# A change to a kernel

A Trainium2 kernel in raw Bass. Each change is traced through the code before it is run; then its result is given, and at the end why.

## The inputs

From the reference program:

~~~python
kernel_name = 'mk_adaln_d1_jaxref_r2_8bb737'
~~~

The reference program's inputs, by name, type and shape:

~~~text
L0_attn_x: float32 [8, 1024, 512]
L0_attn_time_decay: float32 [512]
L0_attn_time_first: float32 [512]
L0_attn_time_mix_key: float32 [1, 1, 512]
L0_attn_time_mix_value: float32 [1, 1, 512]
L0_attn_time_mix_receptance: float32 [1, 1, 512]
L0_attn_Wk: float32 [512, 512]
L0_attn_Wv: float32 [512, 512]
L0_attn_Wr: float32 [512, 512]
L0_attn_Wo: float32 [512, 512]
L0_attn_bo: float32 [512]
L0_ffn_w_gate: float32 [1408, 512]
L0_ffn_w_up: float32 [1408, 512]
L0_ffn_w_down: float32 [512, 1408]
L0_c: float32 [8, 512]
L0_wmod: float32 [512, 3072]
~~~

## The kernel

This version passes the check below. Parts that the changes do not touch are left out, as marked.

~~~python
import numpy as np
import concourse.bass as bass
from concourse import mybir
from contextlib import ExitStack
B, S, H, I = 8, 1024, 512, 1408
P = 128
BLOCK = 16
TILES = B * S // P
SEQ = S // P
KC = H // P
IC = I // P
CH = 2 * P
HALF = I // 2
NB, NBH = H // BLOCK, HALF // BLOCK
PIECE = HALF // 2
MODS = 6
EPS = 1e-5
SX, SW = 16.0, 256.0
SQ = 32.0
TIE = 1.0 + 2.0 ** -21
TINY = 1e-12
C0 = float(round(1.1 * 2 ** 22))
CS_ROOT = float(np.float32(np.sqrt(0.19 * 2 ** 22)))
FIRST, LOOPED = 2, 7
def rwkv_swiglu_kernel(nc, x, time_decay, time_first, share_k, share_v, share_r, wk, wv, wr, wo, bo,
                       w_gate, w_up, w_down, c, wmod, out, mod_dram):
    nc.disable_value_cache = True
    F32, F16, BF16 = mybir.dt.float32, mybir.dt.float16, mybir.dt.bfloat16
    ALU = mybir.AluOpType
    ACT = mybir.ActivationFunctionType
    AX = mybir.AxisListType
# ... lines 32 to 34 left out
    with ctx:
        def sb(name, shape, dt):
            return ctx.enter_context(nc.sbuf_tensor(name, shape, dt))
        def sem(name):
            return ctx.enter_context(nc.semaphore(name))
        w_gu = sb("w_gu", [P, KC, 2, 2, I], F16)
        w_dn = sb("w_dn", [P, 2, IC, H], F16)
        w_pr = sb("w_pr", [P, 4, 2, KC, H], F16)
        tab = sb("tab", [P, 5, H], F32)
        a_mod = sb("a_mod", [P, 2, KC, B], F32)
        a_now = sb("a_now", [P, 3, 2, KC, B], F32)
        a_before = sb("a_before", [P, 3, 2, KC, B], F32)
        mixw = sb("mixw", [P, 3, KC], F32)
        decay = sb("decay", [P, KC], F32)
        bonus = sb("bonus", [P, KC], F32)
        id32 = sb("id32", [P, P], F32)
        id16 = sb("id16", [P, P], F16)
        mhalf = sb("mhalf", [P, 1], F32)
        zcol = sb("zcol", [P, 3 * KC], F32)
        xa = sb("xa", [P, 2, H], F32)
# ... lines 55 to 58 left out
        before = sb("before", [P, 3, KC, P + 1], F32)
        ek = sb("ek", [P, 2, CH], F32)
        ekv = sb("ekv", [P, 2, CH], F32)
        th = sb("th", [P, 2, CH], F32)
# ... lines 63 to 66 left out
        x2 = sb("x2", [P, 4, H], F32)
        st2 = sb("st2", [P, 16], F32)
        hx = sb("hx", [P, H], F32)
        hxl = sb("hxl", [P, 2, H], F16)
# ... lines 71 to 73 left out
        sq = sb("sq", [P, HALF], BF16)
        sqx = sb("sqx", [P, H], BF16)
        nq = sb("nq", [P, HALF], F16)
        sg = sb("sg", [P, 2, PIECE], F32)
        h2 = sb("h2", [P, 2, HALF], F32)
        h2l = sb("h2l", [P, 2, 2, HALF], F16)
        h2T = sb("h2T", [P, 2, IC, P], F16)
        amax = sb("amax", [P, 3, NBH], F32)
        inv = sb("inv", [P, 3, NBH], F32)
        sneg = sb("sneg", [P, 3, NBH], F32)
        shi = sb("shi", [P, 3, NBH], BF16)
        slo = sb("slo", [P, 3, NBH], F16)
        bank = [ctx.enter_context(nc.psum_tensor(f"bank{i}", [P, 512], F32)) for i in range(8)]
# ... lines 87 to 93 stand in the diff
        mod_t, mod_v = sem("mod_t"), sem("mod_v")
        mod_out = sem("mod_out")
        pr_in = [sem(f"pr_in{n}") for n in range(4)]
        pr_t, pr_s, pr_v = sem("pr_t"), sem("pr_s"), sem("pr_v")
# ... lines 98 to 104 stand in the diff
        tab_in = sem("tab_in")
        gb_in = sem("gb_in")
        stored = [sem(f"stored{n}") for n in range(4)]
        ln1_v, ln1_p, ln1_s, ln1_t = (sem(n) for n in ("ln1_v", "ln1_p", "ln1_s", "ln1_t"))
# ... lines 109 to 132 left out
        def reg(eng, value):
            if not isinstance(value, int):
                value = eng.to_reg(value)
                apart(eng)
            return value
        def nth(eng, s, turn, k=None):
# ... lines 139 to 161 left out
        def transpose_h2(s, part):
            rows = h2l[:, :, :, :].rearrange("p a h n -> p a (h n)")
            for n in range(8 * part, min(8 * part + 8, 2 * IC)):
                at, k, a = (n % 8) * P, n // 2, n % 2
                last = nc.tensor.transpose(bank16[1 + part][:, at:at + P], rows[:, a, k * P:(k + 1) * P], id16[:, :])
            last.then_inc(s, 1)
# ... lines 168 to 173 stand in the diff
            if past(later(n, -2)):
                sp.wait_ge(ln1_t, nth(sp, ln1_t, later(n, -2)))
            sp.dma_start(xa[:, n[1] % 2, :], tile_of(xt, n)).then_inc(xa_in[n[1] % 2], 16)
        def ln1_stats(dve, n):
            dve.wait_ge(xa_in[n[1] % 2], came(dve, n, 2))
            if past(later(n, -1)):
                dve.wait_ge(ln1_p, nth(dve, ln1_p, later(n, -1)))
            nc.vector.bn_stats(st1[:, 0:6], xa[:, n[1] % 2, :]).then_inc(ln1_v, 1)
            aggregate(dve, st1, ln1_v, count(ln1_v, n, 1))
        def ln1_factors(pool, n):
            pool.wait_ge(ln1_v, nth(pool, ln1_v, n))
            if past(later(n, -1)):
                pool.wait_ge(ln1_s, nth(pool, ln1_s, later(n, -1)))
            norm_factors(pool, st1, ln1_p, lambda k: count(ln1_p, n, k))
        def ln1_normal(act, n):
            act.wait_ge(ln1_p, nth(act, ln1_p, n))
            nc.scalar.activation(xa[:, n[1] % 2, :], xa[:, n[1] % 2, :], ACT.Identity, scale=st1[:, 9:10],
                                 bias=st1[:, 11:12]).then_inc(ln1_s, 1)
        def ln1_transpose(pe, n):
            pe.wait_ge(ln1_s, nth(pe, ln1_s, n))
            if past(later(n, -1)):
                pe.wait_ge(hT_s, nth(pe, hT_s, later(n, -1)))
            for k in range(KC):
                last = nc.tensor.transpose(ps_t[:, k * P:(k + 1) * P], xa[:, n[1] % 2, k * P:(k + 1) * P], id32[:, :])
            last.then_inc(ln1_t, 1)
        def slot(n):
            return 2 if n[1] % 2 else (n[1] // 2) % 2
        def ln1_last(act, n):
            if past(later(n, -1)):
                act.wait_ge(mix_v, nth(act, mix_v, later(n, -1)))
            if n[1] % SEQ == 0:
                nc.scalar.copy(before[:, :, :, 0:1], zcol[:, :].rearrange("p (m k n) -> p m k n", m=3, n=1)).then_inc(hT_s, 1)
            else:
                act.wait_ge(hT_s, nth(act, hT_s, later(n, -1)))
                nc.scalar.copy(before[:, :, :, 0:1], before[:, :, :, P:P + 1]).then_inc(hT_s, 1)
# ... lines 209 to 215 left out
        def ln1_before(act, n, m):
            act.wait_ge(hT_s, nth(act, hT_s, n, 1))
            ln1_share(act, n, before[:, :, :, 1:P + 1], a_before, m)
        def ln1_now(act, n, m):
            if past(later(n, -1)):
                act.wait_ge(kinl_p, nth(act, kinl_p, later(n, -1), m + 1))
            ln1_share(act, n, now, a_now, m)
# ... lines 223 to 230 left out
        def plain(v):
            return v.rearrange("p (g i j) -> p g i j", j=BLOCK, i=2)
        def plain_scale(v):
            return v.rearrange("p (g i) -> p g i", i=2).unsqueeze(3).to_broadcast([P, v.shape[1] // 2, 2, BLOCK])
        def to_pairs(v):
            return v.rearrange("p (g j i) -> p g i j", j=BLOCK, i=2)
        def paired(v):
            return v.rearrange("p (g j i) -> p g j i", j=BLOCK, i=2)
        def paired_scale(v):
            return v.rearrange("p (g i) -> p g i", i=2).unsqueeze(2).to_broadcast([P, v.shape[1] // 2, BLOCK, 2])
        def quantise(eng, k, src, raw, sq, nb, slot, hi, lo, s, done, tmp=None, grid=None, ready=None, pairs=False, inv_ps=None):
# ... lines 242 to 266 left out
        def square(dst, src):
            return nc.scalar.activation(dst, src, ACT.Square, scale=CS_ROOT)
        def scale_parts(eng, nb, slot, factor, s, done):
            n_, h_, l_ = sneg[:, slot, 0:nb], shi[:, slot, 0:nb], slo[:, slot, 0:nb]
            nc.gpsimd.tensor_scalar(n_, amax[:, slot, 0:nb], -factor / 6.0, -factor * TINY, ALU.mult, ALU.min).then_inc(s, 1)
            eng.wait_ge(s, reg(eng, done(1)))
# ... lines 273 to 281 stand in the diff
        def norm_factors(eng, st, s, done):
            nc.gpsimd.tensor_scalar(st[:, 8:9], st[:, 7:8], EPS, None, ALU.add).then_inc(s, 1)
            eng.wait_ge(s, reg(eng, done(1)))
            nc.gpsimd.tensor_tensor(st[:, 9:10], st[:, 8:9], mhalf[:, :], ALU.pow).then_inc(s, 1)
            eng.wait_ge(s, reg(eng, done(2)))
            nc.gpsimd.tensor_scalar(st[:, 11:12], st[:, 6:7], st[:, 9:10], -1.0, ALU.mult, ALU.mult).then_inc(s, 1)
        stage = mixed[:, :].bitcast(F32)
        wmod_tile = [x2[:, :, :], stage[:, 0:KC * H].rearrange("p (k n) -> p k n", k=KC)]
# ... lines 290 to 361 stand in the diff
                for n, (t, v) in enumerate(((id32, 0.0), (id16, 0.0), (mhalf, -0.5), (zcol, 0.0))):
                    nc.gpsimd.memset(t[:, :], v).then_inc(const_p, 1)
                for n, t in enumerate((id32, id16)):
# ... lines 365 to 452 stand in the diff
                def link(ins):
                    k[0] += 1
                    ins.then_inc(mod_v, 1)
                    dve.wait_ge(mod_v, k[0])
                def modulation(m):
                    to = (0, 1, 2, 4, 3, 5)[m]
                    dve.wait_ge(mod_t, m + 1)
                    row, src = modrow[to], bank[MOD_BANK[m]][0:B, :]
                    if m in (3, 4):
# ... lines 462 to 477 stand in the diff
                                                     mixw[:, m, :].unsqueeze(1).unsqueeze(3).to_broadcast([P, 2, KC, B]), ALU.mult))
# ... lines 479 to 553 stand in the diff
                        last.then_inc(mod_t, 1)
                    if j == MODS:
                        pe.wait_ge(mod_v, ROWS_DONE)
# ... lines 557 to 577 stand in the diff
                def step(g):
                    t, j = g
                    q, n2, n, o = (later(g, k) for k in (6, 2, 1, -1))
# ... lines 581 to 586 stand in the diff
                    if runs(n2) and (j + 2) % SEQ == 0:
                        if past(n):
                            sp.wait_ge(o_v, nth(sp, o_v, n, 1))
                            sp.wait_ge(bias_p, nth(sp, bias_p, n))
# ... lines 591 to 611 left out
                    transposes(1, 5, IC)
                    if runs(n):
                        if runs(g):
                            sp.wait_ge(gu_t, nth(sp, gu_t, g))
# ... lines 616 to 621 stand in the diff
            @block.gpsimd
            def _(pool):
                def low_inputs(n, inputs):
                    at = slot(n) * P
# ... lines 626 to 629 left out
                def step(g):
# ... lines 631 to 643 left out
                    if runs(p3):
                        cp, oc = (p3[1] // 2) % 2, 2 * (p3[1] % 2)
                        pool.wait_ge(rwh_s, nth(pool, rwh_s, p3))
                        nc.gpsimd.tensor_tensor(rw[:, cp, 1, oc:oc + 2, :], th[:, :, :], rw[:, cp, 0, oc:oc + 2, :],
                                                ALU.subtract).then_inc(rwl_p, 1)
                    if runs(q):
# ... lines 650 to 655 stand in the diff
                    if runs(n):
                        pool.wait_ge(xq_v, nth(pool, xq_v, n, 1))
                        scale_parts(pool, NB, 2, SQ, xq_p, lambda k: count(xq_p, n, k))
# ... lines 659 to 689 left out
            def _(act):
# ... lines 691 to 707 left out
                def step(g):
# ... lines 709 to 712 left out
                    if runs(p3):
# ... lines 714 to 717 left out
                        nc.scalar.copy(rw[:, cp, 0, oc:oc + 2, :], th[:, :, :]).then_inc(rwh_s, 1)
                    if runs(g):
# ... lines 720 to 725 stand in the diff
                    if runs(q):
                        ln1_normal(act, q)
# ... lines 728 to 747 left out
                    if runs(n2):
# ... lines 749 to 751 left out
                        nc.scalar.activation(to_pairs(hx[:, :]),
                                             plain(x2[:, n2[1] % 4, :]), ACT.Identity,
                                             scale=st2[:, 9:10], bias=st2[:, 11:12]).then_inc(o_s, 1)
# ... lines 755 to 760 stand in the diff
                def step(g):
                    t, j = g
                    o, n, n2, p4, n5, q = (later(g, k) for k in (-1, 1, 2, 4, 5, 6))
                    attn = ekv[:, :, :].rearrange("p u n -> p (u n)")
# ... lines 765 to 773 left out
                    if runs(o):
# ... lines 775 to 778 left out
                        nc.vector.scalar_tensor_tensor(fin[:, :], ps_o[:, :], 1.0 / (SQ * SW), tab[:, 4, :],
                                                       ALU.mult, ALU.mult).then_inc(fin_v, 1)
                    if runs(g):
                        gated(g, 0)
                    if runs(q):
# ... lines 784 to 789 stand in the diff
                            dve.wait_ge(hT_s, nth(dve, hT_s, n5))
                        dve.wait_ge(h2_v, nth(dve, h2_v, g, 2))
# ... lines 792 to 839 left out
                    if runs(p4):
                        wkv_product(p4)
                        for k in range(2):
# ... lines 843 to 848 stand in the diff
                    dve.wait_ge(sg_s, nth(dve, sg_s, g, i + 1))
                    nc.vector.scalar_tensor_tensor(h2[:, half, at:at + PIECE], bank[2 * (i % 2) + 1][:, 0:PIECE],
                                                   1.0 / (SQ * SW), sg[:, i % 2, :], ALU.mult, ALU.mult).then_inc(h2_v, 1)
# ... lines 852 to 882 left out
            def _(pe):
# ... lines 884 to 904 left out
                def gate_and_up(g, i):
# ... lines 906 to 909 left out
                    for w in range(2):
                        last = products(bank[2 * (i % 2) + w][:, 0:PIECE],
                                        [[xT[:, a, k, :] for a in range(2)] for k in range(KC)],
                                        [[w_gu[:, k, a, w, at:at + PIECE] for a in range(2)] for k in range(KC)])
                    last.then_inc(gu_t, 1)
                def step(g):
                    t, j = g
# ... lines 917 to 922 stand in the diff
                            pe.wait_ge(h2_v, nth(pe, h2_v, later(g, -1)))
                        for i in range(4):
# ... lines 925 to 928 left out
                    if runs(p):
# ... lines 930 to 936 left out
                        for m, dst in enumerate((ps_k, ps_v, ps_r)):
# ... lines 938 to 941 left out
                            for u in range(2):
                                ch = (oc + u) * P
                                last = products(dst[:, u * CH:(u + 1) * CH],
                                                [[w_pr[:, m, a, k, ch:ch + P] for a in range(2)] for k in range(KC)],
                                                [[pair[:, m, a, k] for a in range(2)] for k in range(KC)])
                            last.then_inc(kvr_t, 1)
                    if runs(q):
                        if runs(g):
                            pe.wait_ge(hq_v, nth(pe, hq_v, g, 12))
# ... lines 951 to 956 stand in the diff
                        down(g, 0, 5, 0)
                        down(g, 5, IC, 1)
                def down(g, first, end, part):
# ... lines 960 to 985 left out
    args.append(nc.dram_tensor("mod_dram", (B, 5, H), _mybir.dt.float32, kind="Internal").ap())
# ... lines 987 to 990 left out
~~~

## The check

Each version is built for the chip and then run in the instruction-level simulator with its race detector on. The run must end, and the outputs must be finite and agree with the reference within bounds. A version can fail by a data race, a semaphore race, a deadlock, NaN or inf, wrong values, a read of memory that it has not written, or a refusal by the build. The simulator fills memory that was never written with NaN and refuses most reads of bytes that still belong to an earlier tile. The race detector takes semaphore waits and drains, with what follows from them, as order. Queue order serves between TensorE's matmuls and transposes, except in the row-tile case below; on another engine it does not order a compute instruction's write after an earlier compute instruction's read, whatever the distance. It also counts as data races, when nothing orders them, two engines on one PSUM bank and 32-partition quadrant, reads included; two matmuls from different row tiles of one tiling mode into one bank and quadrant; and two Pool instructions in which different Q7 cores both read or both write the same 16 partitions, the cores being counted from each operand's start partition. A wait on an engine's compute instruction covers its earlier compute instructions. Most reads of SBUF or PSUM bytes last written under another tensor's name are refused, padding included.

## Change 1, to the kernel above

~~~diff
--- before.py
+++ after.py
@@ -87,7 +87,7 @@
         bank16 = [b[:, :].bitcast(F16) for b in bank]
         ps_k, ps_v, ps_r, ps_o, ps_t = bank[4], bank[5], bank[0], bank[6], bank[7]
         ps_inv = [ps_t[:, n * NBH:(n + 1) * NBH] for n in range(3)]
-        small_in = sem("small_in")
+        c_in, small_in = sem("c_in"), sem("small_in")
         wmod_in = [sem(f"wmod_in{n}") for n in range(2)]
         const_p = sem("const_p")
         silu_s = sem("silu_s")
@@ -98,7 +98,8 @@
         wg_in = [sem(f"wg_in{n}") for n in range(4)]
         wg_s, wg_v, wg_p, wg_t = (sem(n) for n in ("wg_s", "wg_v", "wg_p", "wg_t"))
         wg_c = sem("wg_c")
-        wd_in, wd_s, wd_v, wd_p, wd_t = (sem(n) for n in ("wd_in", "wd_s", "wd_v", "wd_p", "wd_t"))
+        wd_in = [sem(f"wd_in{n}") for n in range(2)]
+        wd_s, wd_v, wd_p, wd_t = (sem(n) for n in ("wd_s", "wd_v", "wd_p", "wd_t"))
         wd_c = sem("wd_c")
         xa_in = [sem(f"xa_in{n}") for n in range(2)]
         xr_in = [sem(f"xr_in{n}") for n in range(4)]
@@ -168,6 +169,8 @@
         def runs(turn):
             t, j = turn
             return not isinstance(t, int) or 0 <= j < TILES
+        def fills(turn):
+            return -5 <= turn[1] < KC - 5
         def later(turn, n):
             return turn[0], turn[1] + n
         def ln1_load(sp, n):
@@ -273,9 +276,31 @@
             nc.gpsimd.tensor_copy(h_, n_).then_inc(s, 1)
             eng.wait_ge(s, reg(eng, done(2)))
             nc.gpsimd.tensor_tensor(l_, n_, h_, ALU.subtract).then_inc(s, 1)
-        def times_scale(grid, nb, slot, hi, lo, s):
-            for part, scale in ((hi, shi), (lo, slo)):
-                nc.gpsimd.tensor_tensor(to_pairs(part), plain(grid), plain_scale(scale[:, slot, 0:nb]), ALU.mult).then_inc(s, 1)
+        def flat(v):
+            return v[:, :, :].rearrange("p a n -> p (a n)")
+        amax_w, inv_w, sneg_w, shi_w, slo_w = (flat(v) for v in (amax, inv, sneg, shi, slo))
+        def round_row(k, raw, row, r, a, sq, grid, s):
+            if k == 1:
+                ins = nc.vector.tensor_reduce(a, raw.rearrange("p (g j) -> p g j", j=BLOCK), AX.X, ALU.max,
+                                              apply_absolute_value=True)
+            elif k == 2:
+                ins = nc.vector.tensor_scalar(r, a, TIE / 6.0, TINY, ALU.mult, ALU.max)
+            elif k == 3:
+                ins = nc.vector.reciprocal(r, r)
+            elif k == 4:
+                ins = nc.vector.tensor_tensor(to_pairs(row), plain(raw), plain_scale(r), ALU.mult)
+            elif k == 5:
+                ins = nc.vector.scalar_tensor_tensor(row, sq, C0, row, ALU.add, ALU.add)
+            else:
+                ins = nc.vector.scalar_tensor_tensor(grid, sq, C0, row, ALU.add, ALU.subtract)
+            ins.then_inc(s, 1)
+        def row_scales(eng, blocks, s, done):
+            n_, h_, l_ = sneg_w[:, blocks], shi_w[:, blocks], slo_w[:, blocks]
+            nc.gpsimd.tensor_scalar(n_, amax_w[:, blocks], -SW / 6.0, -SW * TINY, ALU.mult, ALU.min).then_inc(s, 1)
+            eng.wait_ge(s, done(1))
+            nc.gpsimd.tensor_copy(h_, n_).then_inc(s, 1)
+            eng.wait_ge(s, done(2))
+            nc.gpsimd.tensor_tensor(l_, n_, h_, ALU.subtract).then_inc(s, 1)
         def aggregate(eng, st, s, value):
             eng.wait_ge(s, reg(eng, value))
             nc.vector.bn_aggr(st[:, 6:8], st[:, 0:6]).then_inc(s, 1)
@@ -290,72 +315,94 @@
         modrow = [num[0:B, :, :].rearrange("b u n -> b (u n)")[:, 0:H], den[0:B, :, :].rearrange("b u n -> b (u n)")[:, 0:H]]
         mod_last = rw[0:B, :, :, :, :].rearrange("b c a k n -> b (c a k n)").bitcast(F32).rearrange("b (m n) -> b m n", m=4)
         modrow += [mod_last[:, m, :] for m in range(4)]
-        clamp = h2T[0:B, :, :, :].rearrange("b a k c -> b (a k c)").bitcast(F32)[:, 0:2 * H].rearrange("b (m n) -> b m n", m=2)
+        clamp = [ek[0:B, :, :].rearrange("b u n -> b (u n)"), ekv[0:B, :, :].rearrange("b u n -> b (u n)")]
         cT = now[:, 0, :, 0:B]
-        gu_src = [xa[:, 0, :], xa[:, 1, :], ek[:, :, :].rearrange("p u n -> p (u n)"), ekv[:, :, :].rearrange("p u n -> p (u n)")]
-        x2_flat = x2[:, :, :].rearrange("p a n -> p (a n)")
-        gu_tmp, gu_grid = th[:, :, :].rearrange("p u n -> p (u n)"), hxl[:, 0, :]
-        dn_tmp = x2_flat[:, 0:HALF]
-        dn_grid, dn_sq = (x2_flat[:, n * H:(n + 1) * H].bitcast(t)[:, 0:HALF] for n, t in ((2, F16), (3, BF16)))
-        SMALL = 6 + KC
+        NBW = 2 * NB
+        gu_src = [tab[:, 2 * n:2 * n + 2, :] for n in range(2)]
+        gu_row = flat(h2)[:, 0:2 * H]
+        gu_grid = flat(hxl)
+        gu_parts = [h2l[:, a, :, :].rearrange("p h n -> p (h n)")[:, 0:2 * H] for a in range(2)]
+        gu_sq = [bank[2][:, :], bank[6][:, :]]
+        gu_inv = bank[3][:, 0:NBW]
+        def gu_blocks(j):
+            return slice(NBW * (j % 2), NBW * (j % 2) + NBW)
+        x2_flat = flat(x2)
+        down_src = [h2T[:, :, :, :].rearrange("p a k c -> p (a k c)").bitcast(F32), x2_flat[:, H:H + I]]
+        down_row = flat(h2)
+        down_parts = [h2l[:, a, :, :].rearrange("p h n -> p (h n)") for a in range(2)]
+        down_grid = down_parts[1]
+        down_sq = flat(sg).bitcast(BF16)
+        DOWN = slice(0, 2 * NBH)
+        MOD_BANK, AT_BANK = (0, 1, 0, 1, 0, 1), 7
+        PR_BANK = (0, 1, 0, 1)
+        SMALL = 6
         ROWS_DONE, MOD_DONE = 6, 15
-        MOD_BANK = (0, 1, 2, 3, 6, 7)
-        UNROLLED = MODS + 1
-        def each_prep(eng, step):
-            for j in range(UNROLLED):
-                step((0, j))
-            with eng.Fori(0, (IC - UNROLLED) // 2) as t:
-                for j in (UNROLLED, UNROLLED + 1):
-                    step((t, j))
-        def number(g):
-            return g[0] * 2 + g[1]
-        def mixer_row(g):
-            return g[0] * 2 + (g[1] - UNROLLED) if g[1] >= UNROLLED else None
-        def wg_done(g, m, k):
-            return g[0] * 24 + (g[1] * 12 + (2 * (k - 1) + m + 1))
-        def wd_done(r, m, k):
-            return r * 16 + (2 * (k - 1) + m + 1)
-        def pool_done(r, m, k):
-            return r * 10 + (3 * m + k if k < 4 else 6 + 2 * m + (k - 3))
+        MIXED = MODS + 1
+        def each_row(step):
+            for j in range(IC):
+                step(j)
+        def mixer_row(j):
+            return j - MIXED if j >= MIXED else None
+        def wg_done(j, k, m=1):
+            if k == 1:
+                return max(8 * j - 3, 1)
+            if k < 5:
+                return 8 * j + k
+            return 8 * j + 2 * (k - 5) + (m + 6 if j < IC - 1 else m + 5)
+        def pool_done(j, k):
+            return 5 * j + k
+        def wd_done(r, k):
+            return 8 * r + k
         def row_tile(w, r):
-            rows = slice(r * P, (r + 1) * P) if isinstance(r, int) else bass.ds(r * P, P)
-            return w[rows, :]
+            return w[r * P:(r + 1) * P, :]
         def gu_cols(m, half, r):
-            cols = w_gu[:, :, :, m, slice(r * P, r * P + P) if isinstance(r, int) else bass.ds(r * P, P)]
+            cols = w_gu[:, :, :, m, r * P:(r + 1) * P]
             return cols.rearrange("p k a (g j i) -> p (k a) i g j", j=BLOCK, i=2)[:, :, half]
         def gu_psum(m, half):
             return bank16[4 + m][:, :].rearrange("p (t g i j) -> p t i g j", t=2 * KC, j=BLOCK, i=2)[:, :, half]
+        def chan(v):
+            return v.rearrange("(k p) -> p k", p=P)
+        def down_load(sp, r):
+            sp.dma_start(down_src[r % 2], row_tile(w_down, r)).then_inc(wd_in[r % 2], 16)
         with nc.Block() as block:
             @block.sync
             def _(sp):
-                def step(g):
-                    t, j = g
+                def step(j):
                     for m, w in enumerate((w_gate, w_up)):
                         if j >= 2:
-                            sp.wait_ge(wg_v, reg(sp, wg_done((t, j - 2), m, 4)))
-                        sp.dma_start(gu_src[2 * (j % 2) + m], row_tile(w, number(g))).then_inc(wg_in[2 * (j % 2) + m], 16)
+                            sp.wait_ge(wg_v, wg_done(j - 2, 4))
+                        sp.dma_start(gu_src[j % 2][:, m, :], row_tile(w, j)).then_inc(wg_in[2 * (j % 2) + m], 16)
                     if j < MODS:
                         if j >= 2:
                             sp.wait_ge(mod_t, j - 1)
                         sp.dma_start(wmod_tile[j % 2], wmod.rearrange("(k p) n -> p k n", p=P)[:, :, j * H:(j + 1) * H]
                                      ).then_inc(wmod_in[j % 2], 16)
-                    r = mixer_row(g)
-                    if r is None:
-                        if j == UNROLLED - 1:
-                            sp.wait_ge(mod_t, MODS)
-                        return
-                    for m, w in enumerate((wk, wv, wr, wo)):
-                        sp.dma_start(x2[:, m, :], row_tile(w, r)).then_inc(pr_in[m], 16)
-                    sp.dma_start(stage[:, slice(r * I, r * I + I) if isinstance(r, int) else bass.ds(r * I, I)],
-                                 row_tile(w_down, r)).then_inc(wd_in, 16)
-                    sp.wait_ge(pr_t, reg(sp, r * 4 + 4))
-                each_prep(sp, step)
-                sp.wait_ge(wg_v, wg_done((0, IC - 1), 1, 4))
-                for n in range(2):
-                    ln1_load(sp, (0, n))
-                sp.wait_ge(mod_v, MOD_DONE)
-                sp.dma_start(mod_dram[:, 0, :], hx[0:B, :]).then_inc(mod_out, 16)
-                sp.dma_start(mod_dram[:, 1:5, :], mod_last).then_inc(mod_out, 16)
+                    if j == 1:
+                        sp.dma_start(decay[:, :], chan(time_decay), allow_slow_non_contiguous=True).then_inc(small_in, 16)
+                        sp.dma_start(bonus[:, :], chan(time_first), allow_slow_non_contiguous=True).then_inc(small_in, 16)
+                        sp.dma_start(hx[:, :], bo.rearrange("(a h) -> a h", a=1).to_broadcast([P, H])).then_inc(small_in, 16)
+                        for n, m in enumerate((share_k, share_v, share_r)):
+                            sp.dma_start(mixw[:, n, :], chan(m.rearrange("a b h -> (a b h)")), allow_slow_non_contiguous=True
+                                         ).then_inc(small_in, 16)
+                        for n in range(2):
+                            ln1_load(sp, (0, n))
+                    if j == MIXED - 1:
+                        sp.wait_ge(mod_t, MODS)
+                    r = mixer_row(j)
+                    if r is not None:
+                        if r > 0:
+                            sp.wait_ge(pr_t, r * 4)
+                        for m, w in enumerate((wk, wv, wr, wo)):
+                            sp.dma_start(x2[:, m, :], row_tile(w, r)).then_inc(pr_in[m], 16)
+                    if r == 0:
+                        down_load(sp, 0)
+                    if r == 1:
+                        sp.wait_ge(mod_v, MOD_DONE)
+                        sp.dma_start(mod_dram[:, 0, :], hx[0:B, :]).then_inc(mod_out, 16)
+                        sp.dma_start(mod_dram[:, 1:5, :], mod_last).then_inc(mod_out, 16)
+                each_row(step)
+                sp.wait_ge(pr_t, KC * 4)
+                down_load(sp, 1)
                 sp.wait_ge(mod_out, 32)
             @block.gpsimd
             def _(pool):
@@ -365,88 +412,66 @@
                     pool.wait_ge(const_p, n + 1)
                     nc.gpsimd.affine_select(out=t[:, :], in_=t[:, :], compare_op=ALU.not_equal, fill=1.0, base=0,
                                             pattern=[[-1, P]], channel_multiplier=1).then_inc(const_p, 1)
-                def step(g):
-                    for m in range(2):
-                        pool.wait_ge(wg_v, reg(pool, wg_done(g, m, 1)))
-                        scale_parts(pool, NB, m, SW, wg_p, lambda k: pool_done(number(g), m, k))
-                    for m in range(2):
-                        pool.wait_ge(wg_v, reg(pool, wg_done(g, m, 6)))
-                        if g[1] > 0:
-                            pool.wait_ge(wg_t, reg(pool, number(g) * 2 + (m - 1)))
-                        pool.wait_ge(wg_p, reg(pool, pool_done(number(g), m, 3)))
-                        times_scale((nq[:, 0:H], gu_grid)[m], NB, m, h2l[:, 0, m, 0:H], h2l[:, 1, m, 0:H], wg_p)
-                each_prep(pool, step)
-                def down_scales(first, end):
-                    with pool.Fori(first, end) as r:
-                        for m in range(2):
-                            pool.wait_ge(wd_v, reg(pool, wd_done(r, m, 1)))
-                            scale_parts(pool, NBH, m, SW, wd_p, lambda k: r * 6 + (3 * m + k))
-                down_scales(0, KC // 2)
-                ln1_factors(pool, (0, 0))
-                down_scales(KC // 2, KC)
+                def step(j):
+                    pool.wait_ge(wg_v, wg_done(j, 1))
+                    row_scales(pool, gu_blocks(j), wg_p, lambda k: pool_done(j, k))
+                    if j == 4:
+                        ln1_factors(pool, (0, 0))
+                    pool.wait_ge(wg_v, wg_done(j, 6))
+                    if j > 0:
+                        pool.wait_ge(wg_t, 2 * j)
+                    pool.wait_ge(wg_p, pool_done(j, 3))
+                    for part, scale in zip(gu_parts, (shi_w, slo_w)):
+                        nc.gpsimd.tensor_tensor(paired(part), paired(gu_grid), paired_scale(scale[:, gu_blocks(j)]), ALU.mult
+                                                ).then_inc(wg_p, 1)
+                each_row(step)
             @block.scalar
             def _(act):
-                def chan(v):
-                    return v.rearrange("(k p) -> p k", p=P)
                 for k in range(KC):
                     act.dma_start(cT[:, k, :], c.rearrange("b (k p) -> k p b", p=P)[k], allow_slow_non_contiguous=True
-                                  ).then_inc(small_in, 16)
-                act.dma_start(decay[:, :], chan(time_decay), allow_slow_non_contiguous=True).then_inc(small_in, 16)
-                act.dma_start(bonus[:, :], chan(time_first), allow_slow_non_contiguous=True).then_inc(small_in, 16)
-                act.dma_start(hx[:, :], bo.rearrange("(a h) -> a h", a=1).to_broadcast([P, H])).then_inc(small_in, 16)
-                for n, m in enumerate((share_k, share_v, share_r)):
-                    act.dma_start(mixw[:, n, :], chan(m.rearrange("a b h -> (a b h)")), allow_slow_non_contiguous=True
-                                  ).then_inc(small_in, 16)
-                def small_functions():
-                    act.wait_ge(small_in, 16 * SMALL)
-                    nc.scalar.activation(cT, cT, ACT.Silu).then_inc(silu_s, 1)
-                    nc.scalar.activation(decay[:, :], decay[:, :], ACT.Exp).then_inc(silu_s, 1)
-                    nc.scalar.activation(bonus[:, :], bonus[:, :], ACT.Exp).then_inc(silu_s, 1)
-                    act.wait_ge(silu_s, 2)
-                    nc.scalar.activation(decay[:, :], decay[:, :], ACT.Exp, scale=-1.0).then_inc(silu_s, 1)
-                def columns(g):
+                                  ).then_inc(c_in, 16)
+                def columns(j):
                     for m in range(2):
-                        act.wait_ge(wg_t, number(g) * 2 + (m + 1))
+                        act.wait_ge(wg_t, 2 * j + (m + 1))
                         for half in range(2):
-                            nc.scalar.copy(gu_cols(m, half, number(g)), gu_psum(m, half)).then_inc(wg_c, 1)
-                def step(g):
-                    t, j = g
+                            nc.scalar.copy(gu_cols(m, half, j), gu_psum(m, half)).then_inc(wg_c, 1)
+                def step(j):
+                    act.wait_ge(wg_v, wg_done(j, 4))
                     for m in range(2):
-                        act.wait_ge(wg_v, wg_done(g, m, 4))
-                        square((sq, sqx)[m][:, 0:H], h2[:, m, 0:H]).then_inc(wg_s, 1)
+                        square(gu_sq[m], gu_row[:, m * H:(m + 1) * H]).then_inc(wg_s, 1)
                     if j == 0:
-                        small_functions()
-                    r = mixer_row(g)
+                        act.wait_ge(c_in, 16 * KC)
+                        nc.scalar.activation(cT, cT, ACT.Silu).then_inc(silu_s, 1)
+                    if j == 3:
+                        act.wait_ge(small_in, 16 * SMALL)
+                        nc.scalar.activation(decay[:, :], decay[:, :], ACT.Exp).then_inc(silu_s, 1)
+                        nc.scalar.activation(bonus[:, :], bonus[:, :], ACT.Exp).then_inc(silu_s, 1)
+                        act.wait_ge(silu_s, 2)
+                        nc.scalar.activation(decay[:, :], decay[:, :], ACT.Exp, scale=-1.0).then_inc(silu_s, 1)
+                    if j == 5:
+                        ln1_normal(act, (0, 0))
+                    r = mixer_row(j)
                     if r is not None:
                         for m in range(4):
                             act.wait_ge(pr_t, r * 4 + (m + 1))
-                            nc.scalar.activation(w_pr[:, m, 0, :, bass.ds(r * P, P)],
-                                                 bank[m][:, :].rearrange("p (k n) -> p k n", k=KC), ACT.Copy, scale=SW
+                            nc.scalar.activation(w_pr[:, m, 0, :, r * P:(r + 1) * P],
+                                                 bank[PR_BANK[m]][:, :].rearrange("p (k n) -> p k n", k=KC), ACT.Copy, scale=SW
                                                  ).then_inc(pr_s, 1)
                     if j > 0:
-                        columns((t, j - 1))
-                each_prep(act, step)
-                columns((0, IC - 1))
-                def down_columns(first, end):
-                    with act.Fori(first, end) as r:
-                        for m in range(2):
-                            act.wait_ge(wd_v, wd_done(r, m, 4))
-                            square((sq[:, :], dn_sq)[m], h2[:, m, :]).then_inc(wd_s, 1)
-                        for n in range(3):
-                            act.wait_ge(wd_t, r * 3 + (n + 1))
-                            a, z = 4 * n, min(4 * n + 4, IC)
-                            nc.scalar.copy(w_dn[:, :, a:z, bass.ds(r * P, P)].rearrange("p a i n -> p i a n"),
-                                           bank16[1 + n][:, 0:2 * (z - a) * P].rearrange("p (i a n) -> p i a n", a=2, n=P)
-                                           ).then_inc(wd_c, 1)
-                down_columns(0, KC // 2)
-                ln1_normal(act, (0, 0))
-                down_columns(KC // 2, KC)
-                act.wait_ge(mod_v, MOD_DONE + 5)
-                ln1_last(act, (0, 0))
-                for m in range(3):
-                    ln1_before(act, (0, 0), m)
-                for m in range(3):
-                    ln1_now(act, (0, 0), m)
+                        columns(j - 1)
+                    if r == 1:
+                        act.wait_ge(mod_v, MOD_DONE + 5)
+                        ln1_last(act, (0, 0))
+                        ln1_before(act, (0, 0), 0)
+                        ln1_before(act, (0, 0), 1)
+                    if r == 2:
+                        ln1_before(act, (0, 0), 2)
+                        ln1_now(act, (0, 0), 0)
+                    if r == 3:
+                        ln1_now(act, (0, 0), 1)
+                        ln1_now(act, (0, 0), 2)
+                each_row(step)
+                columns(IC - 1)
             @block.vector
             def _(dve):
                 k = [0]
@@ -462,16 +487,17 @@
                         row, src = to_pairs(row), plain(src)
                     link(nc.vector.tensor_scalar(row, src, 1.0 if m in (1, 4) else 0.0, None, ALU.add))
                 def modulation_ends():
+                    dve.wait_ge(small_in, 16 * SMALL)
                     for m in (2, 5):
                         g = modrow[m]
-                        link(nc.vector.scalar_tensor_tensor(clamp[:, 0], g, -1.0, g, ALU.mult, ALU.max))
-                        link(nc.vector.tensor_scalar(clamp[:, 0], clamp[:, 0], 0.25, None, ALU.max))
-                        link(nc.vector.tensor_scalar(clamp[:, 1], g, 0.0, 2.0, ALU.is_ge, ALU.mult))
-                        link(nc.vector.scalar_tensor_tensor(g, clamp[:, 1], -1.0, clamp[:, 0], ALU.add, ALU.mult))
+                        link(nc.vector.scalar_tensor_tensor(clamp[0], g, -1.0, g, ALU.mult, ALU.max))
+                        link(nc.vector.tensor_scalar(clamp[0], clamp[0], 0.25, None, ALU.max))
+                        link(nc.vector.tensor_scalar(clamp[1], g, 0.0, 2.0, ALU.is_ge, ALU.mult))
+                        link(nc.vector.scalar_tensor_tensor(g, clamp[1], -1.0, clamp[0], ALU.add, ALU.mult))
                     link(nc.vector.tensor_tensor(hx[0:B, :], hx[0:B, :], modrow[2], ALU.mult))
                     assert k[0] == MOD_DONE
                     dve.wait_ge(mod_t, MODS + 1)
-                    link(nc.vector.tensor_scalar(a_mod[:, :, :, :], bank[6][:, 0:2 * KC * B].rearrange("p (m k b) -> p m k b", m=2, k=KC),
+                    link(nc.vector.tensor_scalar(a_mod[:, :, :, :], bank[AT_BANK][:, 0:2 * KC * B].rearrange("p (m k b) -> p m k b", m=2, k=KC),
                                                  SX, None, ALU.mult))
                     for m in range(3):
                         link(nc.vector.tensor_tensor(a_now[:, m], a_mod[:, :, :, :],
@@ -479,75 +505,79 @@
                     link(nc.vector.tensor_tensor(a_before[:, :, :, :, :].rearrange("p m a k b -> p m (a k b)"),
                                                  a_mod[:, :, :, :].rearrange("p a k b -> p (a k b)").unsqueeze(1).to_broadcast([P, 3, 2 * KC * B]),
                                                  a_now[:, :, :, :, :].rearrange("p m a k b -> p m (a k b)"), ALU.subtract))
-                def step(g):
-                    t, j = g
-                    for k in range(1, 7):
+                def quantise_row(j, k):
+                    raw, blocks = gu_src[j % 2].rearrange("p m n -> p (m n)"), gu_blocks(j)
+                    if k == 1:
                         for m in range(2):
-                            if k == 1:
-                                dve.wait_ge(wg_in[2 * (j % 2) + m], t * 16 + (j // 2 + 1) * 16)
-                            if k == 5:
-                                dve.wait_ge(wg_s, number(g) * 2 + (m + 1))
-                            if k == 6:
-                                dve.wait_ge(wg_p, pool_done(number(g), m, 1))
-                            quantise(dve, k, h2[:, m, 0:H], gu_src[2 * (j % 2) + m],
-                                     (sq, sqx)[m], NB, m, None, None, wg_v, lambda k: wg_done(g, m, k),
-                                     *((None, None) if m == 0 else (gu_tmp, gu_grid)))
-                    if j == 1:
-                        dve.wait_ge(small_in, 16 * SMALL)
+                            dve.wait_ge(wg_in[2 * (j % 2) + m], 16 * (j // 2 + 1))
+                        if j >= 2:
+                            dve.wait_ge(wg_p, pool_done(j - 2, 1))
+                    if k in (2, 3, 4):
+                        dve.wait_ge(wg_v, wg_done(j, k - 1))
+                    if k < 5:
+                        round_row(k, raw, gu_row, gu_inv, amax_w[:, blocks], None, None, wg_v)
+                        return
+                    if k == 6 and j > 0:
+                        dve.wait_ge(wg_p, pool_done(j - 1, 5))
+                    for m in range(2):
+                        half = slice(m * H, (m + 1) * H)
+                        if k == 5:
+                            dve.wait_ge(wg_s, 2 * j + m + 1)
+                        else:
+                            dve.wait_ge(wg_v, wg_done(j, 5, m))
+                        round_row(k, None, gu_row[:, half], None, None, gu_sq[m], gu_grid[:, half], wg_v)
+                def step(j):
+                    if j == 0:
+                        quantise_row(0, 1)
+                    for k in (2, 3, 4):
+                        quantise_row(j, k)
+                    if j < IC - 1:
+                        quantise_row(j + 1, 1)
+                    for k in (5, 6):
+                        quantise_row(j, k)
+                    if j == 4:
+                        ln1_stats(dve, (0, 0))
                     if 1 <= j <= MODS:
                         modulation(j - 1)
                     if j == MODS:
                         modulation_ends()
-                    r = mixer_row(g)
+                    r = mixer_row(j)
                     if r is not None:
                         for m in range(4):
                             dve.wait_ge(pr_s, r * 4 + (m + 1))
                             nc.vector.scalar_tensor_tensor(
-                                w_pr[:, m, 1, :, bass.ds(r * P, P)], bank[m][:, :].rearrange("p (k n) -> p k n", k=KC), SW,
-                                w_pr[:, m, 0, :, bass.ds(r * P, P)], ALU.mult, ALU.subtract).then_inc(pr_v, 1)
-                each_prep(dve, step)
-                dve.wait_ge(wd_in, 16 * KC)
-                def quantise_down(first, end):
-                    with dve.Fori(first, end) as r:
-                        for k in range(1, 9):
-                            for m in range(2):
-                                if k == 5:
-                                    dve.wait_ge(wd_s, r * 2 + (m + 1))
-                                quantise(dve, k, h2[:, m, :], stage[:, bass.ds(r * I + m * HALF, HALF)],
-                                         (sq, dn_sq)[m], NBH, m, h2l[:, 0, m, :], h2l[:, 1, m, :], wd_v,
-                                         lambda k: wd_done(r, m, k), *((None, None) if m == 0 else (dn_tmp, dn_grid)),
-                                         lambda: dve.wait_ge(wd_p, r * 6 + (3 * m + 3)))
-                quantise_down(0, KC // 2)
-                ln1_stats(dve, (0, 0))
-                quantise_down(KC // 2, KC)
+                                w_pr[:, m, 1, :, r * P:(r + 1) * P], bank[PR_BANK[m]][:, :].rearrange("p (k n) -> p k n", k=KC), SW,
+                                w_pr[:, m, 0, :, r * P:(r + 1) * P], ALU.mult, ALU.subtract).then_inc(pr_v, 1)
+                each_row(step)
             @block.tensor
             def _(pe):
-                def transpose_gu(g):
-                    t, j = g
+                def transpose_gu(j):
+                    pe.wait_ge(wg_p, pool_done(j, 5))
                     for m in range(2):
-                        pe.wait_ge(wg_p, pool_done(number(g), m, 5))
                         if j > 0:
-                            pe.wait_ge(wg_c, t * 8 + (4 * j - 2 + 2 * m))
+                            pe.wait_ge(wg_c, 4 * j - 2 + 2 * m)
                         for k in range(KC):
                             for a in range(2):
-                                at = (2 * k + a) * P
-                                last = nc.tensor.transpose(bank16[4 + m][:, at:at + P], h2l[:, a, m, k * P:(k + 1) * P],
-                                                           id16[:, :])
+                                at, ch = (2 * k + a) * P, m * H + k * P
+                                last = nc.tensor.transpose(bank16[4 + m][:, at:at + P], gu_parts[a][:, ch:ch + P], id16[:, :])
                         last.then_inc(wg_t, 1)
-                def step(g):
-                    t, j = g
-                    r = mixer_row(g)
+                def step(j):
+                    r = mixer_row(j)
                     if r is not None:
                         for m in range(4):
+                            if 4 * r + m >= 2:
+                                pe.wait_ge(pr_v, 4 * r + m - 1)
                             pe.wait_ge(pr_in[m], r * 16 + 16)
                             for k in range(KC):
-                                last = nc.tensor.transpose(bank[m][:, k * P:(k + 1) * P], x2[:, m, k * P:(k + 1) * P], id32[:, :])
+                                last = nc.tensor.transpose(bank[PR_BANK[m]][:, k * P:(k + 1) * P], x2[:, m, k * P:(k + 1) * P], id32[:, :])
                             last.then_inc(pr_t, 1)
                     if j > 0:
-                        transpose_gu((t, j - 1))
+                        transpose_gu(j - 1)
                     if j < MODS:
                         pe.wait_ge(silu_s, 1)
                         pe.wait_ge(wmod_in[j % 2], 16 * (j // 2 + 1))
+                        if j >= 2:
+                            pe.wait_ge(mod_v, j - 1)
                         for k in range(KC):
                             last = nc.tensor.matmul(bank[MOD_BANK[j]][0:B, :], cT[:, k, :], wmod_tile[j % 2][:, k, :],
                                                     start=(k == 0), stop=(k == KC - 1))
@@ -557,21 +587,14 @@
                         for n, m in enumerate((1, 0)):
                             for k in range(KC):
                                 at = (n * KC + k) * B
-                                last = nc.tensor.transpose(bank[6][:, at:at + B], modrow[m][:, k * P:(k + 1) * P], id32[0:B, 0:B])
+                                last = nc.tensor.transpose(bank[AT_BANK][:, at:at + B], modrow[m][:, k * P:(k + 1) * P], id32[0:B, 0:B])
                         last.then_inc(mod_t, 1)
-                    if r is not None:
-                        pe.wait_ge(pr_v, r * 4 + 4)
+                    if r == 1:
+                        pe.wait_ge(mod_v, MOD_DONE + 1)
+                        ln1_transpose(pe, (0, 0))
                 pe.wait_ge(const_p, 6)
-                each_prep(pe, step)
-                transpose_gu((0, IC - 1))
-                def transpose_down(first, end):
-                    with pe.Fori(first, end) as r:
-                        pe.wait_ge(wd_v, wd_done(r, 1, 8))
-                        for part in range(3):
-                            transpose_h2(wd_t, part)
-                transpose_down(0, KC // 2)
-                ln1_transpose(pe, (0, 0))
-                transpose_down(KC // 2, KC)
+                each_row(step)
+                transpose_gu(IC - 1)
         with nc.Block() as block:
             @block.sync
             def _(sp):
@@ -581,6 +604,8 @@
                     if runs(q) and q[1] > 1:
                         ln1_load(sp, q)
                     if runs(n2):
+                        if j == -1:
+                            sp.wait_ge(wd_v, wd_done(3, 4))
                         if past(later(n2, -4)):
                             sp.wait_ge(stored[n2[1] % 4], came(sp, later(n2, -4), 4))
                         sp.dma_start(x2[:, n2[1] % 4, :], tile_of(xt, n2)).then_inc(xr_in[n2[1] % 4], 16)
@@ -616,6 +641,10 @@
                         sp.wait_ge(xq_v, nth(sp, xq_v, n))
                         sp.dma_start_transpose(xT[:, :, :, :].rearrange("p a k n -> p (a k) n"),
                                                hxl[:, :, :].rearrange("p a n -> p (a n)")).then_inc(xt_in, 16)
+                    if j in (-5, -4):
+                        r = j + 5
+                        sp.wait_ge(wd_v, wd_done(r, 4))
+                        down_load(sp, r + 2)
                 each_step(sp, step)
                 for s in stored:
                     sp.wait_ge(s, 16 * TILES // len(stored))
@@ -650,6 +679,10 @@
                         ln1_factors(pool, q)
                     if runs(later(g, 5)):
                         low_inputs(later(g, 5), (0, 1, 2))
+                    if fills(g):
+                        r = j + 5
+                        pool.wait_ge(wd_v, wd_done(r, 1))
+                        row_scales(pool, DOWN, wd_p, lambda k: 3 * r + k)
                     if runs(g):
                         pool.wait_ge(hq_v, nth(pool, hq_v, g, 1))
                         scale_parts(pool, NBH, 0, SQ, hq_p, lambda k: count(hq_p, g, k))
@@ -720,6 +753,9 @@
                         silu(g, 1)
                     if runs(n5):
                         high_inputs(n5, (0, 1, 2))
+                    if fills(g):
+                        act.wait_ge(wd_v, wd_done(j + 5, 4))
+                        square(down_sq, down_row).then_inc(wd_s, 1)
                     if runs(g):
                         silu(g, 2)
                         square_half(g, 0)
@@ -755,6 +791,14 @@
                     if runs(q):
                         for m in range(3):
                             ln1_now(act, q, m)
+                    if fills(g):
+                        r = j + 5
+                        for n in range(3):
+                            act.wait_ge(wd_t, r * 3 + (n + 1))
+                            a, z = 4 * n, min(4 * n + 4, IC)
+                            nc.scalar.copy(w_dn[:, :, a:z, r * P:(r + 1) * P].rearrange("p a i n -> p i a n"),
+                                           bank16[1 + n][:, 0:2 * (z - a) * P].rearrange("p (i a n) -> p i a n", a=2, n=P)
+                                           ).then_inc(wd_c, 1)
                 each_step(act, step)
             @block.vector
             def _(dve):
@@ -784,6 +828,8 @@
                         ln1_stats(dve, q)
                     if runs(n5):
                         mix(n5)
+                    if fills(g):
+                        quantise_down(j + 5)
                     if runs(g):
                         gated(g, 1)
                         if runs(n5):
@@ -843,6 +889,25 @@
                             for u in range(2):
                                 wkv_scan(p4, k, u)
                         wkv_quotient(p4)
+                def quantise_down(r):
+                    dve.wait_ge(wd_in[r % 2], 16 * (r // 2 + 1))
+                    for k in range(1, 9):
+                        if k in (2, 3, 4, 6, 7):
+                            dve.wait_ge(wd_v, wd_done(r, k - 1))
+                        if k == 5:
+                            dve.wait_ge(wd_s, r + 1)
+                        if k == 6 and r > 0:
+                            dve.wait_ge(wd_t, 3 * r)
+                        if k == 7:
+                            dve.wait_ge(wd_p, 3 * r + 3)
+                        if k == 8:
+                            dve.wait_ge(wd_v, wd_done(r, 7))
+                        if k < 7:
+                            round_row(k, down_src[r % 2], down_row, inv_w[:, DOWN], amax_w[:, DOWN], down_sq, down_grid, wd_v)
+                        else:
+                            scale = (shi_w, slo_w)[k - 7]
+                            nc.vector.tensor_tensor(paired(down_parts[k - 7]), paired(down_grid), paired_scale(scale[:, DOWN]), ALU.mult
+                                                    ).then_inc(wd_v, 1)
                 def gated(g, i):
                     half, at = i // 2, (i % 2) * PIECE
                     dve.wait_ge(gu_t, nth(dve, gu_t, g, i + 1))
@@ -917,6 +982,8 @@
                     n, q = later(g, 2), later(g, 6)
                     if runs(g):
                         pe.wait_ge(xt_in, nth(pe, xt_in, g))
+                        if j == 0:
+                            pe.wait_ge(wd_c, 3 * KC)
                         if runs(later(g, 3)):
                             pe.wait_ge(exp_s, nth(pe, exp_s, later(g, 3)))
                         if past(later(g, -1)):
@@ -951,6 +1018,13 @@
                         if runs(later(g, 1)):
                             pe.wait_ge(xq_v, nth(pe, xq_v, later(g, 1), 4))
                         ln1_transpose(pe, q)
+                    if fills(g):
+                        r = j + 5
+                        pe.wait_ge(wd_v, wd_done(r, 8))
+                        if r > 0:
+                            pe.wait_ge(wd_c, 3 * r)
+                        for part in range(3):
+                            transpose_h2(wd_t, part)
                     if runs(g):
                         if runs(n):
                             pe.wait_ge(o_v, nth(pe, o_v, n, 1))
~~~

### Trace

1. Hunks in order.
- Semaphores: `c_in` is new; `wd_in` becomes two semaphores.
- Helpers: `fills(turn)`, `flat`, `round_row` and `row_scales` are added; `times_scale` goes.
- Buffers: gate/up rows use `tab`, flattened `h2`, `hxl`, `h2l`, and PSUM banks 2, 6 (squares) and 3 (inverse). Clamp moves to `ek`/`ekv`. Down rows use `h2T`, `x2` columns 512..1919, `h2`, `h2l` and `sg`.
- Banks: modulation and projection rows share banks 0 and 1; the modulation transposes move to bank 7.
- Block 1: a static 11-row loop on every engine, with tile 0's first LayerNorm folded in.
- Block 2: four `w_down` rows are quantised at turns -5..-2. There are new waits at j=-1 (SP, `wd_v`) and j=0 (PE, `wd_c`).

2. Do the `wg_v` counts agree?
- Vector at j=0: k1→1, k2..k4→2,3,4, k1 of row 1→5, k5→6,7, k6→8,9. `wg_done(0,5,0)=6`, `wg_done(0,6)=9`, `wg_done(1,1)=5`.
- At j=5: k1 is 37 (during step 4), k2..k4 are 42..44, k5 is 46,47, k6 is 48,49.
- At j=10: step 9 ended at 81; k2..k4 give 82..84, k5 85,86, k6 87,88. The `m + 5` branch gives the same.
- Pool makes 3+2 increments per row, matching `5 * j + k`.

3. Is `gu_row` overwritten while k6 of the previous row reads it? k4(j+1) writes it. Before that, k3(j+1) waits `wg_done(j+1,2)=8j+10`, above k6's 8j+9. The early k1(j+1) touches only `tab` and `amax_w`. k2(j+1) writes `gu_inv` after waiting 8j+5, past k4(j) at 8j+4. ACT reads the row for the squares, and k5 waits `wg_s` at 2j+m+1 for its half.

4. PSUM legality and banks.
- Squares leave ACT as fp32, 512 columns, one bank each. k5 and k6 take one PSUM input and one SBUF input; k4 takes `tab` from SBUF and `gu_inv` from PSUM. The Trainium skill's PSUM page allows VectorE one PSUM tensor input, so these are legal.
- ACT rewrites bank 2 or 6 only after `wg_v >= 8j+4`, beyond k6(j-1).
- Transposes go to banks 4 and 5. `wg_c >= 4j-2+2m` is the column copy of row j-1, input m.

5. Pool hazards.
- Blocks 0:64 and 64:128 lie within 132 columns. `amax_w` is reused after `pool_done(j-2,1)`.
- Could `shi_w` be overwritten while part products of j-2 read it? The h_ copy follows `wg_p >= 5j+1`, which counts those products.
- `gu_grid` is guarded by `pool_done(j-1,5)`, the parts by `wg_t >= 2*j`.

6. Values. k4 now writes the paired order and Pool multiplies in paired order, giving the same final layout as before. The square is now fp32 rather than BF16. With C0 = 1.1·2^22 and coefficient 0.19·2^22, v=2.176 reaches 2^23, v near 3.91 reaches 2^24, and v=6 stays below 2^25. Bases within a few units of a binade edge could misround, but that spans under 1e-6 of v, so at most a stray weight moves by one step. `TIE` keeps ties off parity. This cannot move outputs past a bound.

7. Modulation in banks 0/1. PE step j waits `mod_v >= j-1`, the evacuation of row j-2. Six rows give 6; two four-link clamps plus one give 15; the rest reach 20. Step 6 waits `ROWS_DONE`, so projection rows at j=7 find both banks free. For projection index i=4r+m, PE waits `pr_v >= i-1`, exactly the reader of i-2. ACT and Vector read one bank in sequence through `pr_s`, while the next index is in the other bank. `x2` is refilled after `pr_t >= 4r`, first after `mod_t >= 6`.

8. LayerNorm in block 1. `xa` is no longer a weight buffer. Stats at j=4 come after k6(4). Pool's `ln1_factors` blocks row 4's products, but Vector reaches stats needing only `pool_done(3,5)`, so no cycle. Bank 7 is rewritten by `ln1_transpose` after `mod_v >= 16`, the read of `AT_BANK`. ACT's `ln1_last` follows `mod_v >= 20`, past the `cT` reads and the `stage` reads. The bodies of `ln1_last` and `ln1_share` are left out; their order among themselves is unchanged.

9. Small inputs. Four DMAs on `c_in`, six on `small_in`; waits are 64 and 96. Vector waits `small_in` before scaling `hx`. SP stores `hx` and `mod_last` after 15 and waits `mod_out >= 32`.

10. Down fill, values and hazards. Turns -5..-2 give r=0..3, eight `wd_v` increments each.
- k5 waits `wd_s >= r+1`. ACT's write of `sg` waits `8r+4`, past k6 of r-1.
- k6 writes `down_grid`, which aliases part 1; it waits `wd_t >= 3r`. k8 updates it in place on identical elements after waiting on k7.
- k7 waits `wd_p >= 3r+3`, so scales are ready and `amax` is free for the next k1. Pool rewrites scales after `wd_v >= 8r+1`, beyond k8(r-1).
- `flat(sg)` as BF16 is 1408 elements; `h2T` as fp32 is 1408. DOWN is 0:88, and slot 2 starts at 88, disjoint.

11. Down loads against tile loads. Row 0 goes to `h2T`, row 1 to `x2` after `pr_t >= 16`. Row 2 waits `wd_v >= 4`, row 3 waits 12, and the per-buffer targets are 16 and 32. At j=-2 SP loads `x2[:,0]`, outside columns 512..1919. At j=-1 it loads `x2[:,1]` behind `wd_done(3,4)=28`, after k4's read. That closes the overlap.

12. Do the fills deadlock? Vector: `mix(n5)`, then `quantise_down`. ACT: `high_inputs(n5)`, then the square. Pool: `low_inputs`, then scales. PE: `ln1_transpose(q)`, then transposes. Each needs only something placed earlier on its partner. ACT's copies sit at the end of its step and wait on `wd_t`; PE's next fill waits `wd_c >= 3r` from the previous step. Hidden waits in these steps cannot be checked, nor can the binding of `j` in the Pool and ACT steps.

13. Handover at j=0. PE waits `wd_c >= 12` before gate/up reuses banks 0..3. `gated` waits on `gu_t`, which carries that order to `h2` and `h2l`. The chain 12 copies, 12 `transpose_h2` calls, `wd_v` 32 also frees `sg`. Bank 0 is `ps_r`; fills write banks 1..3 only, so the printed prologue products (banks 0, 4, 5) do not meet them.

14. Weighing. No fault is established. The riskiest new access is the down row in `x2` columns 512..1919 beside the residual tile loads, closed by `sp.wait_ge(wd_v, wd_done(3, 4))`. What remains is the unseen part of the second block. The forecast is a pass.

Verdict before the run: it passes the check (chance of passing: 80 in 100).

### Result

The version passed the check. It also gave the right result on a Trainium2 chip.

## Why change 1 passed

A near version failed with a data race:

~~~text
RaceCondition: Single-core race (core 0)
WRITE(amax) without proper synchronization with prior op READ(amax) which is Pool instruction #12, but this WRITE is only synchronized with Pool instructions through #4.
Prior Instruction I-152 :  PL TensorScalarPtr wait:S[wg_v]>=1 out=[dt.float32@sneg_set:[[132, 128], [1, 64]]] in=[dt.float32@amax_set:[[132, 128], [1, 64]], -42.666666666666664, -0.000000000256] op0=AluOpType.mult reverse0=False op1=AluOpType.min reverse1=False apply_transpose=False is_tensor_scalar_addr=False is_scalar_tensor_tensor=False is_tensor_tensor_scan=False negate_second_output=False  update:S[wg_p]++1
[cut]
~~~

From that version to this one:

~~~diff
--- before.py
+++ after.py
@@ -511,4 +511,6 @@
                         for m in range(2):
                             dve.wait_ge(wg_in[2 * (j % 2) + m], 16 * (j // 2 + 1))
+                        if j >= 2:
+                            dve.wait_ge(wg_p, pool_done(j - 2, 1))
                     if k in (2, 3, 4):
                         dve.wait_ge(wg_v, wg_done(j, k - 1))
~~~

The easiest place to break is the early `quantise_row(j + 1, 1)`, which puts row j+1's maxima into one of two alternating blocks, `gu_blocks(j + 1)`. Row 2 reuses the first 64 columns of `amax`. Pool may still be reading them for row 0 in `row_scales`, in its `nc.gpsimd.tensor_scalar(n_, amax_w[:, blocks], ...)`. The line that keeps this right is `dve.wait_ge(wg_p, pool_done(j - 2, 1))`: row 2 waits for 1, and row j for 5j-9, the count of that read.

No earlier Vector wait covers it. k1 of row 2 runs in step 1 before k6(1), and k6(0) has no `wg_p` wait. Later, the last such wait before k1 of row j is k6(j-2), for `pool_done(j - 3, 5)` = 5j-10, one short.

The near version differs only by that wait. Its message names a WRITE of `amax` against Pool's I-152, a read of 64 columns behind `wg_v>=1`, hence row 0. The write is not named by id; it is likely row 2's k1. The deciding rule, from the message and the check's text, is that a write needs a semaphore path from the other engine's earlier read. The Trainium skill agrees that engines synchronise only through semaphores.

The trace in hindsight. The forecast was right. Step 5 decided it, with "`amax_w` is reused after `pool_done(j-2,1)`"; it named the guard but did not test whether another wait already covered it (k6 falls one increment short).

Step 8 is false in "The bodies of `ln1_last` and `ln1_share` are left out": `ln1_last` is printed, with its `mix_v` wait and both `before` copies.

The other counts recompute: 81 and 88 on `wg_v`, 15 and 20 on `mod_v`, 12 on `wd_c`, 28 on `wd_v`.

Step 12's deadlock argument rested partly on left-out lines. The pass settles the hidden waits, the binding of `j` and step 6's rounding for this check. Step 14 ranked the `x2` overlap as riskiest; no run shows that one.

To carry over. When a change issues the first stage of the next row early into a two-block scratch buffer, count whether the writer's last wait reaches the other engine's read from two rows back, since a wait one increment short leaves a race.
